# A change to a kernel

A Trainium2 kernel in raw Bass. Each change is traced through the code before it is run; then its result is given, and at the end why.

## The inputs

The reference program's inputs, by name, type and shape:

~~~text
x: float32 [12500, 128]
src: int32 [200000]
dst: int32 [200000]
edge_weight1: float32 [200000, 1]
L0_gnn_W1: float32 [256, 256]
L0_gnn_b1: float32 [256]
L0_gnn_W2: float32 [512, 128]
L0_gnn_b2: float32 [128]
L1_gnn_W_in: float32 [128, 128]
L1_gnn_b_in: float32 [128]
L1_gnn_Wq: float32 [2, 128, 128]
L1_gnn_bq: float32 [2, 128]
L1_gnn_Wk: float32 [2, 128, 128]
L1_gnn_bk: float32 [2, 128]
L1_gnn_Wv: float32 [2, 128, 128]
L1_gnn_bv: float32 [2, 128]
L1_gnn_We: float32 [2, 1, 128]
L1_gnn_Wskip: float32 [2, 128, 128]
L1_gnn_bskip: float32 [2, 128]
L1_gnn_Wbeta: float32 [2, 384, 1]
L1_gnn_bn_gamma: float32 [2, 128]
L1_gnn_bn_beta: float32 [2, 128]
~~~

## The kernel

This version passes the check below. Parts that the changes do not touch are left out, as marked.

~~~python
from contextlib import ExitStack, contextmanager
import concourse.bass as bass
from concourse import mybir
ALU = mybir.AluOpType
ACT = mybir.ActivationFunctionType
AX_X = mybir.AxisListType.X
F32 = mybir.dt.float32
I32 = mybir.dt.int32
P = 128
N = 12500
E = 200000
D = 128
HID = 256
HEADS = 4
# ... lines 15 to 17 left out
BIG = 1e30
NB = -(-N // P)
NP = NB * P
CH = 32
GR = 4
KG = CH // GR
STEPS = -(-(-(-E // P) + NB - 1) // (P)) * P
STEPS = STEPS if STEPS % (2 * CH) == 0 else STEPS + CH
# ... lines 26 to 31 stand in the diff
QW = D + HEADS
AW = HEADS * (C + 2)
MW = D + 1
RING = 2 * CH
PW = 3 * P + 4
RK = 3
HK = 5
TILES = -(-E // (P * GR)) * GR
GROUPS = TILES // GR
RG = RING // GR
SB = RG * GR
LAPS, REST = divmod(GROUPS, 2 * RG)
EARLY = 8
SUM_BANKS = 4
# ... lines 46 to 48 left out
class Chain:
    def __init__(self, eng, sem):
        self.eng, self.sem, self.base, self.n = eng, sem, 0, 0
    def link(self, ins):
        self.n += 1
        ins.then_inc(self.sem, 1)
        self.eng.wait_ge(self.sem, self.base + self.n)
# ... lines 56 to 59 left out
    def need(self, mark):
# ... lines 61 to 70 left out
def room(nc, phase):
    with ExitStack() as ctx:
        def sb(name, shape, dt=F32):
            return ctx.enter_context(nc.sbuf_tensor(f"{phase}_{name}", shape, dt))
        def psum(name, shape):
            return ctx.enter_context(nc.psum_tensor(f"{phase}_{name}", shape, F32))
        sems = []
        def sem(name):
            sems.append(nc.alloc_semaphore(f"{phase}_{name}"))
            return sems[-1]
        yield sb, psum, sem
    nc.clear_and_free_semaphores(sems)
    nc.all_engine_barrier()
class Tables:
    pass
def bc(ap, dim, shape):
    return ap.unsqueeze(dim).to_broadcast(shape)
def declare(nc, t, ctx):
    def dram(name, shape, dt=F32):
# ... lines 90 to 97 stand in the diff
    t.slot_d = dram("ring_place_of_step", [STEPS], I32)
    t.bank_d = dram("bank_of_step", [STEPS], I32)
    t.end_d = dram("last_step_group_of_block", [NB], I32)
    t.need_d = dram("tile_group_of_step", [STEPS], I32)
    t.last_d = dram("step_group_of_last_use", [STEPS], I32)
    t.step_d = dram("step_records", [STEPS, HK])
    t.place_d = dram("place_rows", [NC_, CH * P])
    t.pen_d = dram("run_penalties", [STEPS, PW])
    t.h_d = dram("sage_in", [NP, D])
# ... lines 107 to 112 left out
    t.kv_d = dram("key_value", [NP, 2 * D])
    t.qreg = sb("query_table", [P, NB * QW])
    t.inv = sb("inverse_degree", [P, NB])
    t.lift = sb("softmax_shift", [P, NB])
    t.iota = sb("iota_row", [P, P])
    t.ident = sb("identity", [P, P])
    t.minus = sb("minus_partition", [P, 1])
    t.hselT = sb("head_rows", [HEADS, HEADS * CH])
    t.hsel = sb("head_of_row", [HEADS * CH, HEADS])
# ... lines 122 to 169 stand in the diff
        both = sb("both", [P, SJ])
        srec = sb("srec", [P, SJ, HK])
# ... lines 172 to 257 stand in the diff
                link(dve.scalar_tensor_tensor(t.hselT[:, :], hv[:, :], CH - 1.0, hv1[:, :], ALU.is_le, ALU.mult))
# ... lines 259 to 335 stand in the diff
    return block_rows(table)[:, bass.ds(g * GB, GB), :]
def sums_of_turn(t, g, width):
    return t.acc[:, bass.ds(g * (GB * width), GB * width)].rearrange("p (j w) -> p j w", w=width)
def staggered(eng, front, back, chain=None, per=0):
    def turn(g, h):
        return g * 2 + h, h, g
    front(turn(0, 0))
    with (chain.turns(NG // 2 - 1, per) if chain else eng.Fori(0, NG // 2 - 1)) as g:
        front(turn(g, 1))
        back(turn(g, 0))
        front(turn(g + 1, 0))
        back(turn(g, 1))
    last = NG // 2 - 1
    front(turn(last, 1))
    back(turn(last, 0))
    back(turn(last, 1))
def in_order(eng, body):
    with eng.Fori(0, NG // 2) as g:
        body((g * 2, 0, g))
        body((g * 2 + 1, 1, g))
class Norm:
# ... lines 357 to 362 left out
    LINKS = 4
    def moments(self, dve, chain, x, h):
        for j in range(GB):
            last = dve.bn_stats(self.stats[:, j, :], x[:, j, :])
        chain.link(last)
        dve.sem_inc(self.go_aggr, 1)
        for j in range(GB):
            last = dve.bn_aggr(self.mv[:, h, j, :], self.stats[:, j, :])
        chain.link(last)
        dve.tensor_scalar(self.var[:, h, :], self.mv[:, h, :, 1], EPS, None, ALU.add).then_inc(self.var_ready, 1)
    def coefficients(self, dve, chain, n, h):
        dve.wait_ge(self.std_ready, n + 1)
        chain.link(dve.reciprocal(self.rstd[:, h, :], self.std[:, h, :]))
        chain.link(dve.scalar_tensor_tensor(self.shift[:, h, :], self.mv[:, h, :, 0], -1.0, self.rstd[:, h, :], ALU.mult, ALU.mult))
        dve.sem_inc(self.ln_ready, 1)
    def root(self, act, n, h):
        act.wait_ge(self.var_ready, n + 1)
        act.activation(self.std[:, h, :], self.var[:, h, :], ACT.Sqrt).then_inc(self.std_ready, 1)
    def apply(self, act, n, h, y, x):
        act.wait_ge(self.ln_ready, n + 1)
        for j in range(GB):
            last = act.activation(y[:, j, :], x[:, j, :], ACT.Relu, bias=self.shift[:, h, j:j + 1],
                                  scale=self.rstd[:, h, j:j + 1])
        return last
# ... lines 387 to 432 stand in the diff
def ahead(turn):
    n, h, g = turn
    return n - 1, 1 - h, g if h else g - 1
class OwnHidden:
    def __init__(self, t, w1, b1, sb, psum, sem):
        self.t, self.w1, self.b1 = t, w1, b1
        self.w1s = sb("own_w1s", [P, HID])
        self.b1s = sb("own_b1s", [P, 2])
        self.hb = sb("own_hb", [P, 2, 2, D])
# ... lines 442 to 445 left out
        self.w_in, self.turned, self.copied, self.made, self.taken = (
            sem(f"own_{k}") for k in ("w_in", "turned", "copied", "made", "taken"))
        self.h_in, self.stored = ([sem(f"own_{k}{h}") for h in range(2)] for k in ("h_in", "stored"))
    def sync(self, sp):
        sp.dma_start(self.w1s[:, :], self.w1[0:P, :]).then_inc(self.w_in, 16)
        sp.dma_start(self.b1s[:, :], self.b1.rearrange("(c k) -> k c", k=P), allow_slow_non_contiguous=True).then_inc(self.w_in, 16)
    def vector(self, dve):
        pass
    def tensor(self, pe, turn):
# ... lines 455 to 457 left out
        if not (isinstance(n, int) and n >= SPANS):
            pe.wait_ge(self.h_in[h], 16 * g + 16)
            if not (isinstance(n, int) and n == 0):
                pe.wait_ge(self.copied, n)
            pe.transpose(self.psT[:, 0:P], self.hb[:, h, 0, :], self.t.ident[:, :])
            pe.transpose(self.psT[:, P:SPAN], self.hb[:, h, 1, :], self.t.ident[:, :]).then_inc(self.turned, 1)
        if not (isinstance(n, int) and n == 0):
            pe.wait_ge(self.copied, n)
# ... lines 466 to 470 left out
    def load(self, act, turn):
        n, h, g = turn
        act.dma_start(self.hb[:, h, :, :], block_rows(self.t.h_d)[:, bass.ds(n * 2, 2), :]).then_inc(self.h_in[h], 16)
    def scalar(self, act, turn):
# ... lines 475 to 479 left out
        if not (isinstance(n, int) and n >= SPANS):
            act.wait_ge(self.turned, n + 1)
            if not (isinstance(n, int) and n == 0):
                act.wait_ge(self.made, n)
            act.activation(self.hT[:, :], self.psT[:, 0:SPAN], ACT.Copy).then_inc(self.copied, 1)
            if not (isinstance(n, int) and n + 2 >= SPANS):
                self.load(act, (n + 2, h, g + 1))
        if not (isinstance(n, int) and n == 0):
            m, b, u = ahead(turn)
            act.wait_ge(self.made, m + 1)
            if not (isinstance(u, int) and u == 0):
                act.wait_ge(self.stored[b], 16 * u)
# ... lines 492 to 495 left out
            act.dma_start(self.t.u_d.rearrange("c p n -> p c n")[:, :, bass.ds(m * SPAN, SPAN)],
                          self.out[:, b, :, :]).then_inc(self.stored[b], 16)
    def finish(self, act):
        for h in range(2):
            act.wait_ge(self.stored[h], 16 * len(range(h, SPANS, 2)))
class OwnOutput:
    def __init__(self, t, w2, b2, sb, psum, sem):
# ... lines 503 to 508 left out
        self.ps = psum("ps_own_out", [P, 512])
        self.w_in, self.ones_ready, self.made, self.taken = (sem(f"own_{k}") for k in ("w_in", "ones_ready", "made", "taken"))
        self.g_in, self.stored = ([sem(f"own_{k}{h}") for h in range(2)] for k in ("g_in", "stored"))
    def sync(self, sp):
        sp.dma_start(self.w2s[:, :, :], self.w2[0:HID, :].rearrange("(c k) o -> k c o", k=P)).then_inc(self.w_in, 16)
        sp.dma_start(self.b2s[:, :], self.b2.rearrange("(a d) -> a d", a=1)).then_inc(self.w_in, 16)
    def vector(self, dve):
        dve.memset(self.ones[:, :], 1.0).then_inc(self.ones_ready, 1)
# ... lines 517 to 531 left out
    def load(self, act, turn):
        n, h, g = turn
        act.dma_start(self.gb[:, h, :, :], self.t.g_d.rearrange("c p n -> p c n")[:, :, bass.ds(n * SPAN, SPAN)]).then_inc(self.g_in[h], 16)
# ... lines 535 to 548 left out
    def finish(self, act):
        for h in range(2):
            act.wait_ge(self.stored[h], 16 * len(range(h, SPANS, 2)))
def sage_edges(nc, t, table, src_cols, tag, own, weight, bias):
    with room(nc, tag) as (sb, psum, sem):
# ... lines 554 to 556 left out
        src = sb("src", [P, 2, SB], I32)
        rel = sb("rel", [P, STEPS])
        slot = sb("slot", [1, STEPS], I32)
        bank = sb("bank", [1, STEPS], I32)
        need = sb("need", [1, STEPS // EARLY], I32)
        newest = sb("newest", [1, STEPS // GR], I32)
        ends = sb("ends", [1, NB], I32)
        lastuse = sb("lastuse", [1, GROUPS], I32)
        ps = psum("ps_sums", [P, SUM_BANKS * 512])
        ones_set, rel_in, slot_in, need_in, ends_in, last_in, go_p = (
# ... lines 567 to 569 left out
        place_free, tiles_in, away_ready, sel_built, sel_ready, sums_ready, bank_free, chain_v = (
            sem(k) for k in ("place_free", "tiles_in", "away_ready", "sel_built", "sel_ready", "sums_ready", "bank_free", "chain_v"))
        with nc.Block() as block:
            @block.sync
            def _(sp):
# ... lines 575 to 590 left out
                sp.dma_start(lastuse[:, :], t.last_d[0:TILES].rearrange("(a g e) -> a g e", a=1, e=GR)[:, :, GR - 1],
                             allow_slow_non_contiguous=True).then_inc(last_in, 16)
# ... lines 593 to 595 left out
                sp.dma_start(need[:, :], t.need_d.rearrange("(a g e) -> a g e", a=1, e=EARLY)[:, :, EARLY - 1],
                             allow_slow_non_contiguous=True).then_inc(need_in, 16)
                sp.dma_start(newest[:, :], t.b_d.rearrange("c t -> (c t)").rearrange("(a g e) -> a g e", a=1, e=GR)[:, :, GR - 1],
                             allow_slow_non_contiguous=True).then_inc(need_in, 16)
# ... lines 600 to 616 left out
            def _(pool):
                def gather(b, k, n):
                    pool.wait_ge(place_free, n)
                    pool.sem_inc(go_p, 1)
                    for i in range(GR):
                        j = k * GR + i
                        pool.indirect_dma_start(
                            msg[:, j * MW:j * MW + D], None, table,
                            bass.IndirectOffsetOnAxis(ap=src[:, b, j:j + 1], axis=0)).then_inc(gathered[k], 16)
# ... lines 626 to 634 left out
            def _(act):
# ... lines 636 to 644 left out
                def build(c, h, k, used):
                    if used is not None:
                        act.wait_ge(sums_ready, KG * used + k + 1)
                    lo = h * CH + k * GR
# ... lines 649 to 743 left out
        w_in, mean_ready, turned, copied, hid_made, both_ready, hid_ready, out_made, nbr_ready, inv_ready, chain_v = (
            sem(k) for k in ("w_in", "mean_ready", "turned", "copied", "hid_made", "both_ready", "hid_ready", "out_made",
                             "nbr_ready", "inv_ready", "chain_v"))
# ... lines 747 to 752 left out
                def load(n):
                    if n >= 2:
                        sp.wait_ge(both_ready, 2 * n - 2)
                    sp.dma_start(own[:, n % 2, :, :], nodes(t.u_d, n)).then_inc(own_in[n % 2], 16)
# ... lines 757 to 862 left out
QUADS = ((0, 2), (2, 4), (4, 6), (6, GB))
def project_weights(sp, w_in, ws, bs, web, a, layer):
    for lo, name in ((0, "q"), (QW, "k"), (QW + D, "v")):
# ... lines 866 to 906 left out
        ln_ready, hn_ready, turned, copied, win_done, res_ready, proj_ready, qkv_ready, z_out, chain_v, chain_p = (
            sem(k) for k in ("ln_ready", "hn_ready", "turned", "copied", "win_done", "res_ready", "proj_ready", "qkv_ready",
                             "z_out", "chain_v", "chain_p"))
# ... lines 910 to 920 left out
                def load(n):
                    if n >= 3:
                        sp.wait_ge(z_ready, n - 2)
                        sp.wait_ge(exp_done, n - 2)
                    sp.dma_start(y[:, n % 3, :, :], block_rows(t.r_d)[:, n * GB:(n + 1) * GB, :]).then_inc(r_in[n % 3], 16)
# ... lines 926 to 960 left out
                def root(n):
                    v, r, c = per_block(var, n), per_block(rstd, n), half[:, n % 2, :]
                    pool.wait_ge(var_ready, n + 1)
                    for _ in range(ROOT_STEPS):
                        link(pool.tensor_tensor(c, r, r, ALU.mult))
                        link(pool.tensor_tensor(c, c, v, ALU.mult))
                        link(pool.tensor_scalar(c, c, -0.5, 1.5, ALU.mult, ALU.add))
                        link(pool.tensor_tensor(r, r, c, ALU.mult))
                    link(pool.tensor_tensor(c, mv[:, n % 2, :, 0], r, ALU.mult))
                    pool.tensor_scalar(per_block(away, n), c, -1.0, None, ALU.mult).then_inc(ln_ready, 1)
# ... lines 971 to 1083 left out
                def apply(n):
                    act.wait_ge(ln_ready, n + 1)
                    if n >= 2:
                        act.wait_ge(turned, n - 1)
                    for j in range(GB):
                        at = n * GB + j
                        last = act.activation(hn[:, n % 2, j, :], z_of(n)[:, j, :], ACT.Relu, bias=away[:, at:at + 1],
                                              scale=rstd[:, at:at + 1])
                    last.then_inc(hn_ready, 1)
# ... lines 1093 to 1124 left out
NEAR = 3
DEN = D - 2 * HEADS
ADDS = (0, 7, 14, 20, 26, CH)
PAIRS_OF = ((0, 4), (4, 7), (7, 10), (10, 13), (13, KP))
def conv_edges(nc, t, tag):
    with room(nc, tag) as (sb, psum, sem):
        HR = HEADS * CH
# ... lines 1132 to 1135 left out
        src = sb("src", [P, 2, CH], I32)
        rel = sb("rel", [P, 2, CH])
        wd = sb("wd", [P, 2, 2, CH])
        blk = sb("blk", [1, 2, CH], I32)
        pen = sb("pen", [HR, 2, PW])
# ... lines 1141 to 1146 left out
        below = sb("below", [HR, P])
# ... lines 1148 to 1163 left out
        rows = psM[0:HR, 0:P]
# ... lines 1165 to 1171 left out
        go_v, go_p, go_t, chain_v = (sem(k) for k in ("go_v", "go_p", "go_t", "chain_v"))
# ... lines 1173 to 1176 left out
        rows_ready, ends_ready, ends_summed, sides_ready, sides_spread, drop_ready, fac_exp, fac_ready = (
            sem(k) for k in ("rows_ready", "ends_ready", "ends_summed", "sides_ready", "sides_spread", "drop_ready",
                             "fac_exp", "fac_ready"))
# ... lines 1180 to 1532 left out
def conv_after(nc, t, layer, a, out):
    final = layer == LAYERS - 1
    with room(nc, f"after{layer}") as (sb, psum, sem):
# ... lines 1536 to 1559 left out
        ps = psum("ps", [P, 4 * 1024])
# ... lines 1561 to 1563 left out
        w_in, p_in, w_ready, p_ready, front_ready, out_ready, skip_ready, xr_ready, turned, copied = (
            sem(k) for k in ("w_in", "p_in", "w_ready", "p_ready", "front_ready", "out_ready", "skip_ready", "xr_ready",
                             "turned", "copied"))
# ... lines 1567 to 1569 left out
        rel_ready, new_ready, proj_ready, qkv_ready, back_turned, lifted, res_ready, h_out, chain_v, chain_p = (
            sem(k) for k in ("rel_ready", "new_ready", "proj_ready", "qkv_ready", "back_turned", "lifted", "res_ready",
                             "h_out", "chain_v", "chain_p"))
        h_in = [sem(f"h_in{n}") for n in range(NG)]
        x_in = [sem(f"x_in{n}") for n in range(NG if final else 0)]
        stored = [sem(f"stored{b}") for b in range(3 if final else 2)]
# ... lines 1576 to 1587 left out
        with nc.Block() as block:
            @block.sync
            def _(sp):
                def load(n):
                    sp.dma_start(hT[:, columns(n)], t.hT_d[:, columns(n)]).then_inc(h_in[n], 16)
# ... lines 1593 to 1596 left out
                sp.dma_start(bskip[:, :], a["L1_gnn_bskip"][layer].rearrange("(d a) -> d a", a=1),
                             allow_slow_non_contiguous=True).then_inc(w_in, 16)
# ... lines 1599 to 1625 left out
            def _(dve):
                chain = Chain(dve, chain_v)
                link = chain.link
                def front(n):
# ... lines 1630 to 1643 left out
                def moments(n):
                    dve.wait_ge(x_ready, n + 1)
                    part = min(GN, N - n * GN) // 2
                    for k in range(2):
                        last = dve.bn_stats(stats[:, 2 * n + k, :], x_of(n)[:, k * part:(k + 1) * part])
                    return last
# ... lines 1650 to 1676 left out
                def take(n, part):
                    lo, hi = QUADS[part]
                    banks = psP[:, 2 * (part % 2):2 * (part % 2) + hi - lo, :]
                    rows = t.qreg[:, n * GB * QW:(n + 1) * GB * QW].rearrange("p (j w) -> p j w", w=QW)[:, lo:hi, :]
# ... lines 1681 to 1706 left out
            def _(pool):
                chain = Chain(pool, chain_p)
# ... lines 1709 to 1727 left out
                if final:
                    for n in range(NG):
                        pool.wait_ge(x_in[n], 16)
# ... lines 1731 to 1733 left out
            def _(pe):
# ... lines 1735 to 1741 left out
                def turn(n):
                    pe.wait_ge(out_ready, n + 1)
                    if n >= 1:
                        pe.wait_ge(copied, n)
# ... lines 1746 to 1748 left out
                    last.then_inc(turned, 1)
                def logit(n):
                    pe.wait_ge(copied, n + 1)
# ... lines 1752 to 1758 left out
                def project(n, part):
                    lo, hi = QUADS[part]
# ... lines 1761 to 1794 left out
            def _(act):
# ... lines 1796 to 1800 left out
                def copy(n):
                    act.wait_ge(turned, n + 1)
                    act.activation(outT[:, n % 3, :], psO, ACT.Copy).then_inc(copied, 1)
# ... lines 1804 to 1808 left out
                def rectify(n):
                    if n >= 3:
                        act.wait_ge(new_ready, n - 2)
                    act.activation(xrT[:, n % 3, :], x_of(n), ACT.Relu, bias=shift[:, 0:1],
                                   scale=mul[:, 0:1]).then_inc(rel_ready, 1)
# ... lines 1814 to 1830 left out
def lay_out(inputs):
    import numpy as np
    a = {name: np.ascontiguousarray(np.asarray(inputs[name])) for name in _IN}
    x = np.zeros((NP, D), a["x"].dtype)
    x[:N] = a["x"]
    src = np.zeros((STEPS * P,), a["src"].dtype)
    src[:E] = a["src"]
    dst = np.full((STEPS * P,), NP - 1, a["dst"].dtype)
# ... lines 1839 to 1851 stand in the diff
        sage_edges(nc, t, t.p_d, a["src_cols"], "second", OwnOutput, a["L0_gnn_W2"], a["L0_gnn_b2"])
        output_project(nc, t, a)
        for layer in range(LAYERS):
            conv_edges(nc, t, f"conv{layer}")
            conv_after(nc, t, layer, a, out)
def kernel(**inputs):
    import numpy as np
# ... lines 1859 to 1868 left out
~~~

## The check

Each version is built for the chip and then run in the instruction-level simulator with its race detector on. The run must end, and the outputs must be finite and agree with the reference within bounds. A version can fail by a data race, a semaphore race, a deadlock, NaN or inf, wrong values, a read of memory that it has not written, or a refusal by the build. The simulator fills memory that was never written with NaN and refuses most reads of bytes that still belong to an earlier tile.

## Change 1, to the kernel above

~~~diff
--- before.py
+++ after.py
@@ -26,6 +26,8 @@
 NC_ = STEPS // CH
 PAIRS = NC_ // 2
 SJ = STEPS // P
+HALVES = ((0, SJ // 2), (SJ // 2, SJ))
+RW = 3 * P + 2
 GB = 7
 NG = NB // GB
 GN = GB * P
@@ -90,8 +92,6 @@
         return nc.dram_tensor(name, shape, dt, kind="Internal").ap()
     def sb(name, shape, dt=F32):
         return ctx.enter_context(nc.sbuf_tensor(name, shape, dt))
-    t.f_d = dram("finish_steps", [STEPS])
-    t.t_d = dram("tile_of_step", [STEPS + 2], I32)
     t.b_d = dram("block_of_step", [NC_, CH], I32)
     t.edge_d = dram("edge_records", [P, RK, STEPS])
     t.src_d = dram("source_records", [P, STEPS], I32)
@@ -122,48 +122,48 @@
     t.tsel = sb("step_of_row", [HEADS * CH, CH])
 def declare_sums(nc, t, ctx):
     t.acc = ctx.enter_context(nc.sbuf_tensor("sums", [P, NB * AW], F32))
-def setup_phase(nc, t, x, src, dst, wgt):
+def setup_phase(nc, t, x, edge_rows, last_dst):
     with room(nc, "setup") as (sb, psum, sem):
         norm = InputNorm(t, x, sb, sem)
-        dlast = sb("dlast", [P, SJ], I32)
-        blast = sb("blast", [P, SJ], I32)
-        blastf = sb("blastf", [P, SJ])
-        fin = sb("fin", [P, SJ])
-        sval = sb("sval", [P, SJ])
+        lastd = sb("lastd", [P, STEPS], I32)
+        lastr = sb("lastr", [SJ, P], I32)
+        tile = sb("tile", [P, STEPS])
+        bfull = sb("bfull", [P, STEPS])
+        fbc = sb("fbc", [P, STEPS])
+        below = sb("below", [P, STEPS])
         part = sb("part", [P, 1])
         hv = sb("hv", [HEADS, HEADS * CH])
         hv1 = sb("hv1", [HEADS, HEADS * CH])
-        fbc = sb("fbc", [P, STEPS])
-        below = sb("below", [P, STEPS])
+        sval = sb("sval", [P, SJ])
+        svalm = sb("svalm", [P, SJ])
+        first = sb("first", [P, SJ])
         tf = sb("tf", [P, SJ])
         ti = sb("ti", [P, SJ], I32)
-        tpi = sb("tpi", [P, SJ], I32)
-        tni = sb("tni", [P, SJ], I32)
         bf = sb("bf", [P, SJ])
-        bi = sb("bi", [P, SJ], I32)
-        tcap = sb("tcap", [P, SJ])
-        tci = sb("tci", [P, SJ], I32)
-        slot = sb("slot", [P, SJ], I32)
-        bank = sb("bank", [P, SJ], I32)
-        tile = sb("tile", [P, STEPS])
+        b128 = sb("b128", [P, SJ])
+        moved = sb("moved", [P, 2, SJ])
         upto = sb("upto", [P, 1])
         ended = sb("ended", [P, 1])
         endi = sb("endi", [P, 1], I32)
         endg = sb("endg", [P, 1], I32)
-        need = sb("need", [P, SJ], I32)
-        fini = sb("fini", [P, SJ], I32)
-        lastuse = sb("lastuse", [P, SJ], I32)
-        b128 = sb("b128", [P, SJ])
-        rows = {k: sb(f"rows_{k}", [P, SJ, P], I32) for k in ("dst", "prev", "next", "src")}
-        wrow = sb("wrow", [P, SJ, P])
+        tval = sb("tval", [SJ, P])
+        tcap = sb("tcap", [SJ, P])
+        tci = sb("tci", [SJ, P], I32)
+        bi = sb("bi", [SJ, P], I32)
+        slot = sb("slot", [SJ, P], I32)
+        need = sb("need", [SJ, P], I32)
+        bank = sb("bank", [SJ, P], I32)
+        finf = sb("finf", [SJ, P])
+        lastuse = sb("lastuse", [SJ, P], I32)
+        rec = sb("rec", [P, SJ, RW], I32)
         df = sb("df", [P, SJ, P])
         sf = sb("sf", [P, SJ, P])
         rel = sb("rel", [P, SJ, P])
         dead = sb("dead", [P, SJ, P])
         inblk = sb("inblk", [P, SJ, P])
         pen = sb("pen", [P, SJ, PW])
-        prevf = sb("prevf", [P, SJ])
-        nextf = sb("nextf", [P, SJ])
+        near = sb("near", [P, 2, SJ])
+        ownd = sb("ownd", [P, 2, SJ])
         contl = sb("contl", [P, SJ])
         contr = sb("contr", [P, SJ])
         one = sb("one", [P, SJ])
@@ -172,86 +172,72 @@
         erec = sb("erec", [P, RK, STEPS])
         srec_i = sb("srec_i", [P, STEPS], I32)
         ps = psum("ps_turn", [P, 4, 512])
-        iotas = sem("iotas")
-        dlast_in = sem("dlast_in")
-        fin_ready = sem("fin_ready")
-        fin_out = sem("fin_out")
-        fbc_in = sem("fbc_in")
-        steps_ready = sem("steps_ready")
-        steps_out = sem("steps_out")
-        near_in = sem("near_in")
-        rows_in = sem("rows_in")
-        chain_v = sem("chain_v")
-        recs_ready = sem("recs_ready")
-        ends_ready = sem("ends_ready")
-        turned = sem("turned")
-        copied = sem("copied")
-        tables_out = sem("tables_out")
-        dst_rows = dst.rearrange("(t e) -> t e", e=P)
-        src_rows = src.rearrange("(t e) -> t e", e=P)
-        wgt_rows = wgt.rearrange("(t e) -> t e", e=P)
+        psR = psum("ps_rows", [P, 512])
+        wrow = rec[:, :, 2 * P:3 * P].bitcast(F32)
+        iotas, last_in, steps_ready, cols_ready, rows_turned, rows_ready, ends_ready, pen_zero = (
+            sem(k) for k in ("iotas", "last_in", "steps_ready", "cols_ready", "rows_turned", "rows_ready", "ends_ready",
+                             "pen_zero"))
+        rows_in = [sem(f"rows_in{n}") for n in range(len(HALVES))]
+        dst_ready, pen_step, rel_ready, pen_ready, srec_ready, turned, copied, tables_out, chain_v = (
+            sem(k) for k in ("dst_ready", "pen_step", "rel_ready", "pen_ready", "srec_ready", "turned", "copied",
+                             "tables_out", "chain_v"))
+        by_row = "(j p) -> j p"
         with nc.Block() as block:
             @block.sync
             def _(sp):
                 with nc.allow_non_contiguous_dma("small tables"):
-                    sp.dma_start(dlast[:, :], dst_rows[:, P - 1:P].rearrange("(j p) o -> p (j o)", p=P),
-                                 allow_slow_non_contiguous=True).then_inc(dlast_in, 16)
-                    sp.wait_ge(fin_ready, 1)
-                    sp.dma_start(t.f_d.rearrange("(j p) -> p j", p=P), fin[:, :],
-                                 allow_slow_non_contiguous=True).then_inc(fin_out, 16)
-                    sp.wait_ge(fin_out, 16)
-                    sp.dma_start(fbc[:, :], t.f_d.partition_broadcast(P)).then_inc(fbc_in, 16)
-                    sp.wait_ge(steps_ready, 1)
-                    sp.dma_start(t.t_d[1:STEPS + 1].rearrange("(j p) -> p j", p=P), ti[:, :],
-                                 allow_slow_non_contiguous=True).then_inc(steps_out, 16)
-                    sp.dma_start(t.t_d[0:1].rearrange("(a b) -> a b", a=1), ti[0:1, 0:1]).then_inc(steps_out, 16)
-                    sp.dma_start(t.t_d[STEPS + 1:STEPS + 2].rearrange("(a b) -> a b", a=1),
-                                 ti[P - 1:P, SJ - 1:SJ]).then_inc(steps_out, 16)
-                    sp.dma_start(t.b_d.rearrange("(j a) b -> (a b) j", a=P // CH), bi[:, :],
-                                 allow_slow_non_contiguous=True).then_inc(steps_out, 16)
-                    for table, rows_i in ((t.slot_d, slot), (t.need_d, need), (t.last_d, lastuse), (t.bank_d, bank)):
-                        sp.dma_start(table.rearrange("(j p) -> p j", p=P), rows_i[:, :],
-                                     allow_slow_non_contiguous=True).then_inc(steps_out, 16)
-                    sp.wait_ge(steps_out, 128)
-                    sp.dma_start(tpi[:, :], t.t_d[0:STEPS].rearrange("(j p) -> p j", p=P),
-                                 allow_slow_non_contiguous=True).then_inc(near_in, 16)
-                    sp.dma_start(tni[:, :], t.t_d[2:STEPS + 2].rearrange("(j p) -> p j", p=P),
-                                 allow_slow_non_contiguous=True).then_inc(near_in, 16)
+                    sp.dma_start(lastd[:, :], last_dst.partition_broadcast(P)).then_inc(last_in, 16)
+                    sp.dma_start(lastr[:, :], last_dst.rearrange(by_row, p=P)).then_inc(last_in, 16)
+                    norm.sync(sp)
+                    sp.wait_ge(rows_ready, 1)
+                    for table, rows_i in ((t.slot_d, slot), (t.need_d, need), (t.last_d, lastuse), (t.bank_d, bank),
+                                          (t.b_d.rearrange("c b -> (c b)"), bi)):
+                        sp.dma_start(table.rearrange(by_row, p=P), rows_i[:, :]).then_inc(tables_out, 16)
                     sp.wait_ge(ends_ready, 1)
                     sp.dma_start(t.end_d.rearrange("(p a) -> p a", a=1), endg[0:NB, :],
                                  allow_slow_non_contiguous=True).then_inc(tables_out, 16)
-                    sp.wait_ge(recs_ready, 1)
-                    sp.dma_start(t.pen_d.rearrange("(j p) w -> p j w", p=P), pen[:, :, :]).then_inc(tables_out, 16)
+                    places = t.place_d.rearrange("(j a) (b e) -> (a b) j e", a=P // CH, e=P)
+                    for n, (lo, hi) in enumerate(HALVES):
+                        sp.wait_ge(rel_ready, n + 1)
+                        sp.dma_start(places[:, lo:hi, :], rel[:, lo:hi, :]).then_inc(tables_out, 16)
+                        sp.wait_ge(pen_ready, n + 1)
+                        sp.dma_start(t.pen_d.rearrange("(j p) w -> p j w", p=P)[:, lo:hi, :], pen[:, lo:hi, :]).then_inc(tables_out, 16)
+                        sp.wait_ge(copied, hi)
+                        sp.dma_start(t.edge_d[:, :, P * lo:P * hi], erec[:, :, P * lo:P * hi]).then_inc(tables_out, 16)
+                        sp.dma_start(t.src_d[:, P * lo:P * hi], srec_i[:, P * lo:P * hi]).then_inc(tables_out, 16)
+                    sp.wait_ge(srec_ready, 1)
                     sp.dma_start(t.step_d.rearrange("(j p) w -> p j w", p=P), srec[:, :, :],
                                  allow_slow_non_contiguous=True).then_inc(tables_out, 16)
-                    sp.dma_start(t.place_d.rearrange("(j a) (b e) -> (a b) j e", a=P // CH, e=P), rel[:, :, :]).then_inc(tables_out, 16)
-                    sp.wait_ge(copied, SJ)
-                    sp.dma_start(t.edge_d, erec[:, :, :]).then_inc(tables_out, 16)
-                    sp.dma_start(t.src_d, srec_i[:, :]).then_inc(tables_out, 16)
-                    sp.wait_ge(tables_out, 96)
+                    sp.wait_ge(tables_out, 16 * (7 + 4 * len(HALVES)))
             @block.gpsimd
             def _(pool):
                 pool.iota(t.iota[:, :], [[1, P]], 0, 0, allow_small_or_imprecise_dtypes=True).then_inc(iotas, 1)
                 pool.iota(part[:, :], [[0, 1]], 0, 1, allow_small_or_imprecise_dtypes=True).then_inc(iotas, 1)
+                pool.iota(hv[:, :], [[1, HEADS * CH]], 0, -CH, allow_small_or_imprecise_dtypes=True).then_inc(iotas, 1)
                 pool.iota(sval[:, :], [[P, SJ]], 0, 1, allow_small_or_imprecise_dtypes=True).then_inc(iotas, 1)
+                pool.iota(svalm[:, :], [[P, SJ]], -1, 1, allow_small_or_imprecise_dtypes=True).then_inc(iotas, 1)
+                pool.iota(first[:, :], [[P, SJ]], 1 - NB, 0, allow_small_or_imprecise_dtypes=True).then_inc(iotas, 1)
+                pool.iota(tval[:, :], [[1, P]], 0, P, allow_small_or_imprecise_dtypes=True).then_inc(iotas, 1)
                 pool.iota(tile[:, :], [[1, STEPS]], 0, 0, allow_small_or_imprecise_dtypes=True).then_inc(iotas, 1)
-                pool.iota(hv[:, :], [[1, HEADS * CH]], 0, -CH, allow_small_or_imprecise_dtypes=True).then_inc(iotas, 1)
+                for lo, hi in ((0, 1), (P, P + 1), (3 * P + 1, PW)):
+                    pool.memset(pen[:, :, lo:hi], 1.0).then_inc(pen_zero, 1)
                 pool.wait_ge(steps_ready, 1)
-                def gather(out, table, index, j):
-                    pool.indirect_dma_start(out[:, j, :], None, table,
-                                            bass.IndirectOffsetOnAxis(ap=index[:, j:j + 1], axis=0)).then_inc(rows_in, 16)
-                for j in range(SJ):
-                    gather(rows["dst"], dst_rows, ti, j)
-                    gather(rows["src"], src_rows, ti, j)
-                    gather(wrow, wgt_rows, ti, j)
-                pool.wait_ge(near_in, 32)
-                for j in range(SJ):
-                    gather(rows["prev"], dst_rows, tpi, j)
-                    gather(rows["next"], dst_rows, tni, j)
+                for n, (lo, hi) in enumerate(HALVES):
+                    for j in range(lo, hi):
+                        pool.indirect_dma_start(rec[:, j, :], None, edge_rows,
+                                                bass.IndirectOffsetOnAxis(ap=ti[:, j:j + 1], axis=0)).then_inc(rows_in[n], 16)
+                for n, (lo, hi) in enumerate(HALVES):
+                    part_of = [P, hi - lo, P]
+                    pool.wait_ge(dst_ready, n + 1)
+                    pool.tensor_tensor(pen[:, lo:hi, 1:P], df[:, lo:hi, 1:P], df[:, lo:hi, 0:P - 1], ALU.subtract).then_inc(pen_step, 1)
+                    pool.tensor_tensor(pen[:, lo:hi, P + 1:2 * P + 1], df[:, lo:hi, :],
+                                       df[:, lo:hi, 0:1].to_broadcast(part_of), ALU.subtract).then_inc(pen_step, 1)
+                    pool.tensor_tensor(pen[:, lo:hi, 2 * P + 1:3 * P + 1], df[:, lo:hi, :],
+                                       df[:, lo:hi, P - 1:P].to_broadcast(part_of), ALU.subtract).then_inc(pen_step, 1)
             @block.vector
             def _(dve):
                 link = Chain(dve, chain_v).link
-                dve.wait_ge(iotas, 5)
+                dve.wait_ge(iotas, 8)
                 link(dve.tensor_scalar(t.ident[:, :], t.iota[:, :], part[:, 0:1], None, ALU.is_equal))
                 link(dve.tensor_scalar(t.minus[:, :], part[:, 0:1], -1.0, None, ALU.mult))
                 link(dve.tensor_scalar(hv1[:, :], hv[:, :], 0.0, None, ALU.is_ge))
@@ -259,77 +245,120 @@
                 corner = t.ident[0:HEADS * CH, 0:HEADS * CH]
                 dve.tensor_reduce(t.hsel[:, :], corner.rearrange("p (h t) -> p h t", h=HEADS), AX_X, ALU.add)
                 dve.tensor_reduce(t.tsel[:, :], corner.rearrange("p (h t) -> p t h", h=HEADS), AX_X, ALU.add)
-                dve.wait_ge(dlast_in, 16)
-                link(dve.tensor_scalar(blast[:, :], dlast[:, :], 7, None, ALU.arith_shift_right))
-                link(dve.tensor_copy(blastf[:, :], blast[:, :]))
-                dve.tensor_tensor(fin[:, :], blastf[:, :], sval[:, :], ALU.add).then_inc(fin_ready, 1)
-                dve.wait_ge(fbc_in, 16)
+                link(dve.tensor_scalar(first[:, :], first[:, :], 0.0, None, ALU.max))
+                dve.wait_ge(last_in, 32)
+                link(dve.tensor_scalar(lastd[:, :], lastd[:, :], 7, None, ALU.arith_shift_right))
+                link(dve.tensor_copy(bfull[:, :], lastd[:, :]))
+                link(dve.tensor_tensor(fbc[:, :], bfull[:, :], tile[:, :], ALU.add))
+                def count(out, j, lo, hi, against, op):
+                    lo, hi = max(lo, 0), min(hi, STEPS)
+                    link(dve.tensor_scalar(below[:, 0:hi - lo], fbc[:, lo:hi], against[:, j:j + 1], 0.0, op, ALU.add,
+                                           accum_out=out))
                 for j in range(SJ):
-                    link(dve.tensor_scalar(below[:, :], fbc[:, :], sval[:, j:j + 1], 0.0, ALU.is_lt, ALU.add,
-                                           accum_out=tf[:, j:j + 1]))
+                    count(tf[:, j:j + 1], j, P * j + 1 - NB, P * j + P - 1, sval, ALU.is_lt)
+                link(dve.tensor_tensor(tf[:, :], tf[:, :], first[:, :], ALU.add))
+                dve.tensor_copy(ti[:, :], tf[:, :]).then_inc(steps_ready, 1)
                 link(dve.tensor_tensor(bf[:, :], sval[:, :], tf[:, :], ALU.subtract))
-                link(dve.tensor_copy(ti[:, :], tf[:, :]))
-                link(dve.tensor_scalar(tcap[:, :], tf[:, :], TILES - 1.0, None, ALU.min))
+                dve.sem_inc(cols_ready, 1)
+                link(dve.tensor_scalar(b128[:, :], bf[:, :], float(P), None, ALU.mult))
+                for j in range(SJ):
+                    count(moved[:, 0, j:j + 1], j, P * j - NB, P * j + P - 1, svalm, ALU.is_equal)
+                    count(moved[:, 1, j:j + 1], j, P * j + 1 - NB, P * j + P, sval, ALU.is_equal)
+                link(dve.tensor_scalar(lastr[:, :], lastr[:, :], 7, None, ALU.arith_shift_right))
+                link(dve.tensor_copy(finf[:, :], lastr[:, :]))
+                link(dve.tensor_tensor(finf[:, :], finf[:, :], tval[:, :], ALU.add))
+                link(dve.tensor_copy(lastuse[:, :], finf[:, :]))
+                link(dve.tensor_scalar(lastuse[:, :], lastuse[:, :], GR.bit_length() - 1, None, ALU.arith_shift_right))
+                dve.wait_ge(rows_turned, 1)
+                link(dve.tensor_scalar(tcap[:, :], psR[0:SJ, 0:P], TILES - 1.0, None, ALU.min))
                 link(dve.tensor_copy(tci[:, :], tcap[:, :]))
-                dve.tensor_scalar(slot[:, :], tci[:, :], RING - 1, None, ALU.bitwise_and)
-                link(dve.tensor_copy(bi[:, :], bf[:, :]))
-                dve.tensor_scalar(bank[:, :], bi[:, :], SUM_BANKS - 1, None, ALU.bitwise_and)
-                dve.tensor_scalar(need[:, :], tci[:, :], GR.bit_length() - 1, None, ALU.arith_shift_right)
-                link(dve.tensor_copy(fini[:, :], fin[:, :]))
-                link(dve.tensor_scalar(lastuse[:, :], fini[:, :], GR.bit_length() - 1, None, ALU.arith_shift_right))
-                dve.tensor_scalar(b128[:, :], bf[:, :], float(P), None, ALU.mult).then_inc(steps_ready, 1)
-                link(dve.tensor_tensor(below[:, :], fbc[:, :], tile[:, :], ALU.subtract))
-                link(dve.tensor_scalar(tile[:, :], below[:, :], part[:, 0:1], 0.0, ALU.is_le, ALU.add, accum_out=upto[:, :]))
+                link(dve.tensor_copy(bi[:, :], psR[0:SJ, P:2 * P]))
+                link(dve.tensor_scalar(need[:, :], tci[:, :], GR.bit_length() - 1, None, ALU.arith_shift_right))
+                link(dve.tensor_scalar(bank[:, :], bi[:, :], SUM_BANKS - 1, None, ALU.bitwise_and))
+                link(dve.tensor_scalar(slot[:, :], tci[:, :], RING - 1, None, ALU.bitwise_and))
+                dve.sem_inc(rows_ready, 1)
+                link(dve.tensor_scalar(below[:, :], bfull[:, :], part[:, 0:1], 0.0, ALU.is_le, ALU.add, accum_out=upto[:, :]))
                 link(dve.tensor_tensor(ended[:, :], upto[:, :], part[:, :], ALU.add))
                 link(dve.tensor_scalar(ended[:, :], ended[:, :], STEPS - 1.0, None, ALU.min))
                 link(dve.tensor_copy(endi[:, :], ended[:, :]))
                 dve.tensor_scalar(endg[:, :], endi[:, :], GR.bit_length() - 1, None, ALU.arith_shift_right).then_inc(ends_ready, 1)
-                norm.vector(dve)
-                dve.wait_ge(rows_in, 16 * 5 * SJ)
-                link(dve.tensor_copy(df[:, :, :], rows["dst"][:, :, :]))
-                link(dve.tensor_copy(sf[:, :, :], rows["src"][:, :, :]))
-                full = [P, SJ, P]
-                link(dve.tensor_tensor(rel[:, :, :], df[:, :, :], bc(b128[:, :], 2, full), ALU.subtract))
-                link(dve.tensor_scalar(inblk[:, :, :], rel[:, :, :], 0.0, None, ALU.is_ge))
-                link(dve.scalar_tensor_tensor(inblk[:, :, :], rel[:, :, :], P - 1.0, inblk[:, :, :],
-                                              ALU.is_le, ALU.mult))
-                link(dve.tensor_scalar(dead[:, :, :], inblk[:, :, :], -1.0, BIG, ALU.add, ALU.mult))
-                link(dve.memset(pen[:, :, :], 0.0))
-                link(dve.tensor_tensor(pen[:, :, 1:P], df[:, :, 1:P], df[:, :, 0:P - 1], ALU.is_equal))
-                link(dve.tensor_tensor(pen[:, :, P + 1:2 * P + 1], df[:, :, :],
-                                       df[:, :, 0:1].to_broadcast(full), ALU.is_equal))
-                link(dve.tensor_tensor(pen[:, :, 2 * P + 1:3 * P + 1], df[:, :, :],
-                                       df[:, :, P - 1:P].to_broadcast(full), ALU.is_equal))
-                link(dve.tensor_scalar(pen[:, :, :], pen[:, :, :], -1.0, BIG, ALU.add, ALU.mult))
-                link(dve.tensor_copy(prevf[:, :], rows["prev"][:, :, P - 1]))
-                link(dve.tensor_copy(nextf[:, :], rows["next"][:, :, 0]))
-                link(dve.tensor_tensor(contl[:, :], prevf[:, :], df[:, :, 0], ALU.is_equal))
-                link(dve.tensor_tensor(contr[:, :], nextf[:, :], df[:, :, P - 1], ALU.is_equal))
-                link(dve.tensor_tensor(one[:, :], df[:, :, 0], df[:, :, P - 1], ALU.is_equal))
+                def records(n):
+                    lo, hi = HALVES[n]
+                    full = [P, hi - lo, P]
+                    of = slice(lo, hi)
+                    dve.wait_ge(rows_in[n], 16 * (hi - lo))
+                    link(dve.tensor_copy(df[:, of, :], rec[:, of, 0:P]))
+                    dve.sem_inc(dst_ready, 1)
+                    link(dve.tensor_tensor(rel[:, of, :], df[:, of, :], bc(b128[:, of], 2, full), ALU.subtract))
+                    link(dve.tensor_scalar(inblk[:, of, :], rel[:, of, :], 0.0, None, ALU.is_ge))
+                    link(dve.scalar_tensor_tensor(inblk[:, of, :], rel[:, of, :], P - 1.0, inblk[:, of, :],
+                                                  ALU.is_le, ALU.mult))
+                    link(dve.tensor_scalar(dead[:, of, :], inblk[:, of, :], -1.0, BIG, ALU.add, ALU.mult))
+                    link(dve.tensor_copy(sf[:, of, :], rec[:, of, P:2 * P]))
+                    dve.sem_inc(rel_ready, 1)
+                def penalties(n):
+                    lo, hi = HALVES[n]
+                    dve.wait_ge(pen_zero, 3)
+                    dve.wait_ge(pen_step, 3 * n + 3)
+                    dve.tensor_scalar(pen[:, lo:hi, :], pen[:, lo:hi, :], 0.0, -BIG, ALU.not_equal, ALU.mult).then_inc(pen_ready, 1)
+                for n in range(NG + 1):
+                    if n < NG:
+                        norm.front_vector(dve, n)
+                    if n > 0:
+                        norm.back_vector(dve, n - 1)
+                    if n == NG // 2:
+                        records(0)
+                    if n == NG // 2 + 2:
+                        penalties(0)
+                records(1)
+                link(dve.tensor_copy(near[:, :, :], rec[:, :, 3 * P:RW].rearrange("p j k -> p k j")))
+                link(dve.tensor_copy(ownd[:, 0, :], df[:, :, P - 1]))
+                link(dve.tensor_copy(ownd[:, 1, :], df[:, :, 0]))
+                link(dve.tensor_tensor(near[:, :, :], near[:, :, :], ownd[:, :, :], ALU.subtract))
+                link(dve.tensor_tensor(near[:, :, :], near[:, :, :], moved[:, :, :], ALU.mult))
+                link(dve.tensor_tensor(near[:, :, :], near[:, :, :], ownd[:, :, :], ALU.add))
+                link(dve.tensor_tensor(contl[:, :], near[:, 0, :], ownd[:, 1, :], ALU.is_equal))
+                link(dve.tensor_tensor(contr[:, :], near[:, 1, :], ownd[:, 0, :], ALU.is_equal))
+                link(dve.tensor_tensor(one[:, :], ownd[:, 0, :], ownd[:, 1, :], ALU.is_equal))
                 link(dve.tensor_scalar(srec[:, :, 0], contl[:, :], -1.0, BIG, ALU.add, ALU.mult))
                 link(dve.tensor_tensor(both[:, :], contl[:, :], one[:, :], ALU.mult))
                 link(dve.tensor_scalar(srec[:, :, 1], both[:, :], -1.0, BIG, ALU.add, ALU.mult))
                 link(dve.tensor_scalar(srec[:, :, 2], contr[:, :], -1.0, BIG, ALU.add, ALU.mult))
                 link(dve.tensor_tensor(both[:, :], contr[:, :], one[:, :], ALU.mult))
                 link(dve.tensor_scalar(srec[:, :, 3], both[:, :], -1.0, BIG, ALU.add, ALU.mult))
-                dve.tensor_copy(srec[:, :, 4], rel[:, :, 0]).then_inc(recs_ready, 1)
+                dve.tensor_copy(srec[:, :, 4], rel[:, :, 0]).then_inc(srec_ready, 1)
+                penalties(1)
             @block.tensor
             def _(pe):
-                pe.wait_ge(recs_ready, 1)
-                for j in range(SJ):
-                    if j >= 4:
-                        pe.wait_ge(copied, j - 3)
-                    for k, rows_f in enumerate((rel, wrow, dead, sf)):
-                        last = pe.transpose(ps[:, j % 4, P * k:P * k + P], rows_f[:, j, :], t.ident[:, :])
-                    last.then_inc(turned, 1)
+                pe.wait_ge(cols_ready, 1)
+                pe.transpose(psR[0:SJ, 0:P], tf[:, :], t.ident[:, :])
+                pe.transpose(psR[0:SJ, P:2 * P], bf[:, :], t.ident[:, :]).then_inc(rows_turned, 1)
+                for n, (lo, hi) in enumerate(HALVES):
+                    pe.wait_ge(rel_ready, n + 1)
+                    for j in range(lo, hi):
+                        if j >= 4:
+                            pe.wait_ge(copied, j - 3)
+                        for k, rows_f in enumerate((rel, wrow, dead, sf)):
+                            last = pe.transpose(ps[:, j % 4, P * k:P * k + P], rows_f[:, j, :], t.ident[:, :])
+                        last.then_inc(turned, 1)
             @block.scalar
             def _(act):
-                norm.scalar(act)
-                for j in range(SJ):
-                    act.wait_ge(turned, j + 1)
-                    act.activation(erec[:, :, P * j:P * j + P],
-                                   ps[:, j % 4, 0:RK * P].rearrange("p (k t) -> p k t", k=RK), ACT.Copy)
-                    act.activation(srec_i[:, P * j:P * j + P], ps[:, j % 4, RK * P:4 * P], ACT.Copy).then_inc(copied, 1)
+                def copies(n):
+                    for j in range(*HALVES[n]):
+                        act.wait_ge(turned, j + 1)
+                        act.activation(erec[:, :, P * j:P * j + P],
+                                       ps[:, j % 4, 0:RK * P].rearrange("p (k t) -> p k t", k=RK), ACT.Copy)
+                        act.activation(srec_i[:, P * j:P * j + P], ps[:, j % 4, RK * P:4 * P], ACT.Copy).then_inc(copied, 1)
+                act.sem_inc(norm.h_ready, 2)
+                for n in range(NG + 1):
+                    if n < NG:
+                        norm.front_scalar(act, n)
+                    if n > 0:
+                        norm.back_scalar(act, n - 1)
+                    if n == NG // 2 + 1:
+                        copies(0)
+                copies(1)
+                norm.finish(act)
 def block_rows(table):
     return table.rearrange("(a p) f -> p a f", p=P)
 def rows_of_turn(table, g):
@@ -387,46 +416,41 @@
 def x_of_turn(t, n):
     return t.qreg[:, bass.ds(n * GN, GN)].rearrange("p (j d) -> p j d", d=D)
 class InputNorm:
+    LOADS = 4
     def __init__(self, t, x, sb, sem):
         self.t, self.x = t, x
         self.hb = sb("norm_hb", [P, 2, GB, D])
         self.h_ready, self.chain_v = sem("norm_h_ready"), sem("norm_chain_v")
-        self.x_in = [sem(f"norm_x_in{h}") for h in range(2)]
+        self.x_in = [sem(f"norm_x_in{h}") for h in range(self.LOADS)]
         self.stored = [sem(f"norm_stored{h}") for h in range(2)]
         self.norm = Norm(sb, sem)
-    def vector(self, dve):
-        chain = Chain(dve, self.chain_v)
-        def front(turn):
-            n, h, g = turn
-            dve.wait_ge(self.x_in[h], 16 * g + 32)
-            self.norm.moments(dve, chain, x_of_turn(self.t, n), h)
-        def back(turn):
-            n, h, g = turn
-            dve.wait_ge(self.h_ready, n + 1)
-            self.norm.coefficients(dve, chain, n, h)
-        staggered(dve, front, back, chain, 2 * Norm.LINKS)
-    def scalar(self, act):
+        self.chain = None
+    def sync(self, sp):
+        for n in range(NG):
+            b, turn = n % self.LOADS, n // self.LOADS
+            if turn > 0:
+                sp.wait_ge(self.x_in[b], 16 * turn)
+            sp.dma_start(x_of_turn(self.t, n), rows_of_turn(self.x, n)).then_inc(self.x_in[b], 16)
+    def front_vector(self, dve, n):
+        if n == 0:
+            self.chain = Chain(dve, self.chain_v)
+        dve.wait_ge(self.x_in[n % self.LOADS], 16 * (n // self.LOADS) + 16)
+        self.norm.moments(dve, self.chain, x_of_turn(self.t, n), n % 2)
+    def back_vector(self, dve, n):
+        dve.wait_ge(self.h_ready, n + 1)
+        self.norm.coefficients(dve, self.chain, n, n % 2)
+    def front_scalar(self, act, n):
+        self.norm.root(act, n, n % 2)
+    def back_scalar(self, act, n):
+        h = n % 2
+        if n >= 2:
+            act.wait_ge(self.stored[h], 16 * (n // 2))
+        self.norm.apply(act, n, h, self.hb[:, h, :, :], x_of_turn(self.t, n)).then_inc(self.h_ready, 1)
+        act.wait_ge(self.h_ready, n + 3)
+        act.dma_start(rows_of_turn(self.t.h_d, n), self.hb[:, h, :, :]).then_inc(self.stored[h], 16)
+    def finish(self, act):
         for h in range(2):
-            act.sem_inc(self.x_in[h], 16)
-        def load(turn):
-            n, h, g = turn
-            act.wait_ge(self.x_in[h], 16 * g + 16)
-            act.dma_start(x_of_turn(self.t, n), rows_of_turn(self.x, n)).then_inc(self.x_in[h], 16)
-        in_order(act, load)
-        act.sem_inc(self.h_ready, 2)
-        for h in range(2):
-            act.sem_inc(self.stored[h], 16)
-        def front(turn):
-            self.norm.root(act, turn[0], turn[1])
-        def back(turn):
-            n, h, g = turn
-            act.wait_ge(self.stored[h], 16 * g + 16)
-            self.norm.apply(act, n, h, self.hb[:, h, :, :], x_of_turn(self.t, n)).then_inc(self.h_ready, 1)
-            act.wait_ge(self.h_ready, n + 3)
-            act.dma_start(rows_of_turn(self.t.h_d, n), self.hb[:, h, :, :]).then_inc(self.stored[h], 16)
-        staggered(act, front, back)
-        for h in range(2):
-            act.wait_ge(self.stored[h], 16 * (NG // 2) + 16)
+            act.wait_ge(self.stored[h], 16 * (NG // 2))
 SPAN = 2 * P
 SPANS = NP // SPAN
 assert SPANS == 4 * LAPS + 1 and SPANS + 1 <= NC_
@@ -1839,13 +1863,25 @@
     dst[:E] = a["dst"]
     wgt = np.zeros((STEPS * P,), a["edge_weight1"].dtype)
     wgt[:E] = a["edge_weight1"].reshape(-1)
-    a.update(x=x, src=src, dst=dst, edge_weight1=wgt, src_cols=np.ascontiguousarray(src.reshape(STEPS, P).T))
+    rows = dst.reshape(STEPS, P)
+    rec = np.zeros((STEPS, RW), np.int32)
+    rec[:, 0:P] = rows
+    rec[:, P:2 * P] = src.reshape(STEPS, P)
+    rec[:, 2 * P:3 * P] = wgt.reshape(STEPS, P).view(np.int32)
+    rec[1:, 3 * P] = rows[:-1, P - 1]
+    rec[0, 3 * P] = rows[0, P - 1]
+    rec[:-1, 3 * P + 1] = rows[1:, 0]
+    rec[-1, 3 * P + 1] = rows[-1, 0]
+    for name in ("src", "dst", "edge_weight1"):
+        del a[name]
+    a.update(x=x, edge_rows=rec, last_dst=np.ascontiguousarray(rows[:, P - 1]),
+             src_cols=np.ascontiguousarray(src.reshape(STEPS, P).T))
     return a
 def program(nc, a, out):
     t = Tables()
     with ExitStack() as ctx:
         declare(nc, t, ctx)
-        setup_phase(nc, t, a["x"], a["src"], a["dst"], a["edge_weight1"])
+        setup_phase(nc, t, a["x"], a["edge_rows"], a["last_dst"])
         declare_sums(nc, t, ctx)
         sage_edges(nc, t, t.h_d, a["src_cols"], "first", OwnHidden, a["L0_gnn_W1"], a["L0_gnn_b1"])
         sage_dense(nc, t, a["L0_gnn_W1"], a["L0_gnn_W2"])
~~~

### Trace

1. Hunks in order.
 - Constants: `HALVES`, `RW`.
 - `declare`: DRAM `t.f_d` and `t.t_d` go.
 - `setup_phase` buffers: `lastd`, `lastr`, `bfull`, row-layout `[SJ, P]` tables, `moved`, `near`, `ownd`, one `rec` in place of four gathered row sets and the old `wrow`.
 - PSUM `psR`; semaphores `rows_in[2]`, `rel_ready`, `pen_step` and others.
 - SP: loads, `norm.sync`, tables by half.
 - Pool: eight iotas, three memsets, 13 gathers, six subtracts.
 - DVE: windowed counts, `records`, `penalties`, norm interleaved.
 - PE: two small transposes, halves. ACT: `copies` interleaved.
 - `InputNorm`: Python loops, four load semaphores.
 - `lay_out` and `program`: packed `edge_rows`, `last_dst`.

2. Constants. NB = 98, NP = 12544, ceil(E/P) = 1563, and 1563 + 97 = 1660 rounds to STEPS = 1664. SJ = 13, NC_ = 52, `HALVES` = ((0,6),(6,13)), RW = 386, PW = 388, NG = 14, TILES = 1564.

3. Space. Persistent: `qreg` 51744 plus about 2470, so 54.2 KB. Setup room: five [P, STEPS] buffers 33280, `rec` 20072, five row sets 33280, `pen` 20176, `erec` 19968, `srec_i` 6656, nine [SJ, P] tables 4608, norm about 7700, the rest about 2700, so about 148.4 KB. The sum of about 202.6 KB lies under about 212,800 bytes with some 10 KB left. PSUM holds `ps` in four banks and `psR` in one.

4. Count windows. fbc[t] = block + t lies in [t, t+97]. For `tf`, s = 128j + p. Every t below 128j-97 has fbc ≤ 128j-1 < s, so it always counts, and `first` = max(128j-97, 0) adds exactly those. Every t ≥ s never counts; the top `P * j + P - 1` reaches t = 128j+126, enough for p = 127. With j = 0 the window is [0,127) and `first` is 0; j = 6 gives [671,895), `first` 671; j = 12 gives [1439,1663). All are correct.

5. `moved`. Row 0 asks for fbc == s-1, so t lies in [s-98, s-1], which over p is [128j-98, 128j+126]: the window `P * j - NB` to `P * j + P - 1`. Row 1 asks for fbc == s: [128j-97, 128j+127], again the window. fbc increases strictly, so each count is 0 or 1.

6. Do the neighbours match the old gathers? When the tile does not move, the old previous row is the own row, column P-1, which is `ownd[:, 0]`; the old next is column 0, `ownd[:, 1]`. The blend own + moved*(near-own) gives these. At s = 0 nothing equals -1, so the own value stays, as `t_d[0:1]` gave. At s = 1663 tile 1566 has fbc = 1663 and moved = 1, but tiles 1566 and 1567 are both padding with 12543, the same value. Integers below 2^24 stay exact.

7. `pen`. Memset columns 0, 128 and 385..387; subtracts write 1..127, 129..256 and 257..384. All 388 columns are written. `ALU.not_equal, ALU.mult` with -BIG turns 1.0 into -BIG and a zero difference into 0, matching the old result. `penalties(n)` waits `pen_zero` 3 and `pen_step` 3n+3. Half 1's increments need `dst_ready` 2, raised in `records(1)` after `penalties(0)` in DVE order, so the value 3 has one source. Pool reads the same partitions it owns, and `df` comes from DVE behind `dst_ready`.

8. First-read check. `iotas` has eight increments and the wait is 8. `last_in` is 32 for two loads. `link` ends each in-place step but the one in `penalties`, which increments `pen_ready`. `ti` carries `steps_ready`. `rec[:, j, :]` is filled by 6 and 7 gathers; the waits are 96 and 112, the whole totals, so no partial value can pass. `wrow` is a view of `rec`; PE reads it behind `rel_ready`, which follows the `rows_in` wait. Same-size `bitcast` keeps alignment.

9. Row tables. PE waits `cols_ready` after `ident`, `tf` and `bf` are done. [128,13] turned gives [13,128], which fits `psR[0:SJ, 0:P]`; `bf` takes columns 128..255. Could two transposes in one bank disturb each other? The Trainium skill's PSUM page says the flag clears bits, not data, and disjoint columns with nothing accumulating are fine. DVE reads after `rows_turned`; PE moves on to other banks, so there is no collision. `slot`, `need`, `bank` and `lastuse` equal the old formulas; `tval` = e + 128j restores the step number. `b_d` flat index c*32+b equals s.

10. Norm loads. Load n waits `16 * turn` on its own semaphore, so one load is in flight on each; DVE waits `16 * (n // 4) + 16`. n = 0 needs 16, n = 7 needs 32 on x_in[3], n = 13 needs 64 on x_in[1]. The Trainium skill's DMA page warns about two DMAs in flight sharing one semaphore; the SP wait excludes it. Stores: n = 2 waits 16, n = 13 waits 96, the finish waits 112 = seven stores.

11. Norm buffers. `front(n)` rewrites `var[h]`; `coefficients(n-2)` ran one trip earlier and waited for `root(n-2)`. `rstd` and `shift` for n wait `h_ready` n+1 = 2 + (n-1), so `apply(n-2)` is done. `std[h]`: ACT passed `ln_ready` n-1 in the previous trip. The order matches the old staggered one.

12. Deadlock? DVE trip 7 does front 7, back 6 (needs `apply(4)`), then `records(0)`, which needs only Pool's gathers. ACT trip 8 does front 8, back 7, then `copies(0)`, which needs `turned` 1..6; PE needs `rel_ready` 1 from DVE trip 7 and, at j = 4 and 5, `copied` 1 and 2. DVE trip 9 needs `apply(6)` and Pool's subtracts. Trip 11 needs `apply(8)`, after `copies(0)`. PE at j = 6 waits `copied` 3 and `rel_ready` 2. SP never feeds back except through loads placed before its first table wait. No cycle.

13. SP's early reads. Half 0 of `erec` is read after `copied` 6 while ACT writes columns from 768 up. The strided rows interleave, but the bytes are disjoint: columns 0..767 of each k against 768..1663. `rel` and `pen` halves are contiguous and disjoint. `tables_out`: 5 + 1 + 1 + 8 = 15 DMAs, and the wait is 16*15 = 240.

14. Host side. `edge_rows` carries dst, src, weight bits, previous last and next first; the shapes fit 386. Lines that bind inputs in `kernel`, and possible other users of `t.t_d` or `a["src"]`, are left out; the printed callers use `src_cols` only.

15. Forecast. No fault was met. The riskiest new access is the DMA read of `erec` half 0 beside ACT's writes, closed by `sp.wait_ge(copied, hi)` and disjoint columns; next is the pen hand-over from Pool to DVE, closed by `dve.wait_ge(pen_step, 3 * n + 3)`. The change should pass.

Verdict before the run: it passes the check (chance of passing: 86 in 100).

### Result

The version passed the check. It also gave the right result on a Trainium2 chip.

## Why change 1 passed

A near version failed with a semaphore race:

~~~text
SemaphoreRace: DVE (I-507) waits for semaphore $120 setup_rows_in >= 96, which can be met by Pool (I-119) (incremented it to 16), Pool (I-122) (incremented it to 32), Pool (I-125) (incremented it to 48), Pool (I-128) (incremented it to 64), Pool (I-131) (incremented it to 80), Pool (I-134) (incremented it to 96) and also by Pool (I-140) (incremented it to 128), Pool (I-143) (incremented it to 144), Pool (I-146) (incremented it to 160), Pool (I-149) (incremented it to 176), Pool (I-152) (incremented it to 192), Pool (I-155) (incremented it to 208): on hardware the wait may pass after either.
~~~

From that version to this one:

~~~diff
--- before.py
+++ after.py
@@ -178,6 +178,7 @@
             sem(k) for k in ("iotas", "last_in", "steps_ready", "cols_ready", "rows_turned", "rows_ready", "ends_ready",
                              "pen_zero"))
-        rows_in, dst_ready, pen_step, rel_ready, pen_ready, srec_ready, turned, copied, tables_out, chain_v = (
-            sem(k) for k in ("rows_in", "dst_ready", "pen_step", "rel_ready", "pen_ready", "srec_ready", "turned", "copied",
+        rows_in = [sem(f"rows_in{n}") for n in range(len(HALVES))]
+        dst_ready, pen_step, rel_ready, pen_ready, srec_ready, turned, copied, tables_out, chain_v = (
+            sem(k) for k in ("dst_ready", "pen_step", "rel_ready", "pen_ready", "srec_ready", "turned", "copied",
                              "tables_out", "chain_v"))
         by_row = "(j p) -> j p"
@@ -222,7 +223,8 @@
                     pool.memset(pen[:, :, lo:hi], 1.0).then_inc(pen_zero, 1)
                 pool.wait_ge(steps_ready, 1)
-                for j in range(SJ):
-                    pool.indirect_dma_start(rec[:, j, :], None, edge_rows,
-                                            bass.IndirectOffsetOnAxis(ap=ti[:, j:j + 1], axis=0)).then_inc(rows_in, 16)
+                for n, (lo, hi) in enumerate(HALVES):
+                    for j in range(lo, hi):
+                        pool.indirect_dma_start(rec[:, j, :], None, edge_rows,
+                                                bass.IndirectOffsetOnAxis(ap=ti[:, j:j + 1], axis=0)).then_inc(rows_in[n], 16)
                 for n, (lo, hi) in enumerate(HALVES):
                     part_of = [P, hi - lo, P]
@@ -285,5 +287,5 @@
                     full = [P, hi - lo, P]
                     of = slice(lo, hi)
-                    dve.wait_ge(rows_in, 16 * hi)
+                    dve.wait_ge(rows_in[n], 16 * (hi - lo))
                     link(dve.tensor_copy(df[:, of, :], rec[:, of, 0:P]))
                     dve.sem_inc(dst_ready, 1)
~~~

The place most likely to break is the hand-over of the gathered rows in `rec` from Pool's DMAs to `records(n)` on the vector engine. The change reads the first half before the second is needed, so a wait must prove that gathers 0 to 5 have landed. Here `rows_in[0]` receives 6 × 16 = 96 and `rows_in[1]` receives 7 × 16 = 112. `dve.wait_ge(rows_in[n], 16 * (hi - lo))` asks for each whole total, so nothing else can meet it.

The near version counted all 13 gathers on one semaphore and waited `16 * hi`. Its message says `>= 96` can be met by the six Pool increments up to 96 and also by later ones, named from I-140 to I-155 (up to 208). The message does not say why it lists none that reaches 112.

The rule stands in the message and in the Trainium skill's DMA page. A DMA's engines finish independently, and increments of later DMAs in flight on a shared semaphore can fill the count before an earlier one has fully landed. In the kernel before the change one semaphore was safe, because `dve.wait_ge(rows_in, 16 * 5 * SJ)` asked for 1040, the sum of all 65 gathers. The passing version also gave the right result on the chip. The near version on a chip: not run.

The trace in hindsight. The forecast was right. Step 8 decided it: "the waits are 96 and 112, the whole totals, so no partial value can pass" is the closing fact, recounted as 6 and 7 gathers.

Step 3 is false in one count. "nine [SJ, P] tables 4608" should be ten: `lastr`, `tval`, `tcap`, `tci`, `bi`, `slot`, `need`, `bank`, `finf` and `lastuse`, 5120 bytes. That adds 512 bytes to a sum of about 202.6 KB, which stays below about 212,800.

Step 15 names the `erec` read as riskiest, while the near run failed at the gathers. Step 14 rested on left-out lines for other users of `t.t_d` and the binding in `kernel`; the pass settles both for this build.

To carry over. When one bulk consumer of several DMAs is split into parts that start early, check that each part's wait equals the full total of a semaphore that only that part's DMAs increment, or, where it is a prefix of a shared count, that every increment it does not count is ordered after the wait or after the increments it counts.
